# A change to a kernel

A Trainium2 kernel in Tile for eight cores. Each change is traced through the code before it is run; then its result is given, and at the end why.

## The inputs

From the reference program:

~~~python
kernel_name = 'mk_macaron_d1_jaxref_r2_fcdcc5'
_drawn_inputs = setup_float32
def setup_float32(seed: int=0):
    np.random.seed(seed)
    _w = jnp.asarray
    def _L0_attn_setup():
        import jax, jax.numpy as jnp
        import numpy as np
        import math
        B, T, D, H = (2, 1024, 512, 16)
        DH = D // H
        def _rope_tensor(t, dh):
            pos = jnp.arange(t, dtype=jnp.float32)
            angles = pos[:, None] / 10000.0 ** (jnp.arange(0, dh, 2, dtype=jnp.float32) / dh)
            rope = jnp.stack([jnp.cos(angles), jnp.sin(angles)], axis=-1).reshape(t, dh)
            return rope
        def _rotate(x):
            return jnp.stack([-x[..., 1::2], x[..., 0::2]], axis=-1).reshape(x.shape)
        key = jax.random.key(0)
        k1, k2, k3 = jax.random.split(key, 3)
        x = jax.random.normal(k1, (B, T, D), dtype=jnp.float32)
        Wqkv = jax.random.normal(k2, (3 * D, D), dtype=jnp.float32) * 0.02
        bqkv = jnp.zeros((3 * D,), dtype=jnp.float32)
        Wproj = jax.random.normal(k3, (D, D), dtype=jnp.float32) * 0.02
        bproj = jnp.zeros((D,), dtype=jnp.float32)
        return {'x': x, 'Wqkv': Wqkv, 'bqkv': bqkv, 'Wproj': Wproj, 'bproj': bproj}
    _L0_attn_in = _L0_attn_setup()
    def _L0_ffn_setup():
        import jax, jax.numpy as jnp
        import numpy as np
        D_MODEL = 512
        M = 64
        INNER = 16
        key = jax.random.key(0)
        ks = jax.random.split(key, 9)
        def init(k, shape, fan_in):
            bound = 1.0 / np.sqrt(fan_in)
            return jax.random.uniform(k, shape, jnp.float32, -bound, bound)
        x = jax.random.normal(ks[0], (16, 2048, D_MODEL), dtype=jnp.float32)
        Win = init(ks[1], (D_MODEL, M), D_MODEL)
        bin_ = init(ks[2], (M,), D_MODEL)
        W1 = init(ks[3], (M, INNER), 1)
        b1 = init(ks[4], (M, INNER), 1)
        W2 = init(ks[5], (M, INNER), INNER)
        b2 = init(ks[6], (M,), INNER)
        Wout = init(ks[7], (M, D_MODEL), M)
        bout = init(ks[8], (D_MODEL,), M)
        return {'x': x, 'Win': Win, 'bin_': bin_, 'W1': W1, 'b1': b1, 'W2': W2, 'b2': b2, 'Wout': Wout, 'bout': bout}
    _L0_ffn_in = _L0_ffn_setup()
    _d = {'L0_attn_x': _L0_attn_in['x'], 'L0_attn_Wqkv': _L0_attn_in['Wqkv'], 'L0_attn_bqkv': _L0_attn_in['bqkv'], 'L0_attn_Wproj': _L0_attn_in['Wproj'], 'L0_attn_bproj': _L0_attn_in['bproj'], 'L0_ffn_Win': _L0_ffn_in['Win'], 'L0_ffn_bin_': _L0_ffn_in['bin_'], 'L0_ffn_W1': _L0_ffn_in['W1'], 'L0_ffn_b1': _L0_ffn_in['b1'], 'L0_ffn_W2': _L0_ffn_in['W2'], 'L0_ffn_b2': _L0_ffn_in['b2'], 'L0_ffn_Wout': _L0_ffn_in['Wout'], 'L0_ffn_bout': _L0_ffn_in['bout']}
    _x0 = _d['L0_attn_x']
    _d['L0_attn_x'] = jax.random.normal(jax.random.fold_in(jax.random.key(0), 1), (4, 2048, 512), dtype=_x0.dtype)
    del _x0
    return _d
def setup_float32(seed=0):
    import zlib
    import numpy as np
    out = dict(_drawn_inputs(seed))
    spreads = {'L0_attn_bqkv': (0.0, 0.1), 'L0_attn_bproj': (0.0, 0.1)}
    factors = {'L0_ffn_bin_': 8.0}
    for name, (base, spread) in spreads.items():
        noise = np.random.default_rng([zlib.crc32(name.encode()), seed]).standard_normal(out[name].shape)
        drawn = base * np.exp(spread * noise) if base else spread * noise
        out[name] = jnp.asarray(drawn.astype(out[name].dtype))
    for name, factor in factors.items():
        out[name] = (out[name] * factor).astype(out[name].dtype)
    return out
def setup_inputs():
    return {k: jnp.asarray(v).astype(jnp.bfloat16) for k, v in setup_float32(0).items()}
~~~

## The kernel

This version passes the check below.

~~~python
import ml_dtypes
import numpy as np
from concourse import mybir
from concourse.libnrt import (
    TRN2_NUM_CORES_PER_NODE,
    PhysicalAddress,
    get_dma_mask_from_physical,
    logical_to_physical_core_id,
)
F32 = mybir.dt.float32
BF16 = mybir.dt.bfloat16
ACT = mybir.ActivationFunctionType
OP = mybir.AluOpType
POOL = mybir.EngineType.Pool
D = 512
H = 16
DH = 32
NG = 4
NQ = 4
CW = 256
LT = 1024
VW = 33
S_BUFS = 3
W_BUFS = 1
LOW = 2.0 ** -60
LEAD = 5
def input_shard_spec():
    return {"L0_attn_x": (("core_a", "core_b"), None, None)}
def _tables():
    d = np.arange(DH)
    c = np.arange(LT)
    rope = np.zeros((2, 128, 2, LT), np.float32)
    mask = np.zeros((2, 128, 2, 64), np.float32)
    i = np.arange(64)
    for r in range(2):
        t = 128 * (c // 64) + 64 * r + c % 64
        ang = t[None, :] / 10000.0 ** ((d - d % 2)[:, None] / DH)
        tab = np.where((d % 2)[:, None] == 0, np.cos(ang), np.sin(ang))
        rope[r, :, 0] = np.tile(tab, (4, 1))
        rope[r, :, 1] = np.tile(1.0 - tab, (4, 1))
        own = (i[:, None] <= i[None, :]).astype(np.float32)
        other = np.full((64, 64), float(r))
        mask[r, 0:64, 0], mask[r, 64:128, 0] = other, own
        mask[r, 0:64, 1], mask[r, 64:128, 1] = own, other
    rot = np.zeros((128, 128), np.float32)
    for k in range(0, 128, 2):
        rot[k + 1, k] = -1.0
        rot[k, k + 1] = 1.0
    ones = np.zeros((128, 128), np.float32)
    ones[0] = 1.0
    const = np.stack([np.eye(128, dtype=np.float32), rot, ones], 1)
    causal = np.zeros((2, 128, 2, 4, 128), np.float32)
    for r in range(2):
        for j in range(2):
            query = (256 * j + 128 * (np.arange(128) // 64) + 64 * r + np.arange(128) % 64)
            for m in range(4):
                halves = (r, 1 - r) if m % 2 == 0 else (1 - r, r)
                key = np.concatenate([128 * m + 64 * w + i for w in halves])
                causal[r, :, j, m] = np.where(key[None] <= query[:, None], 0.0, -3e38)
    return (x.astype(ml_dtypes.bfloat16) for x in (rope, mask, const, causal))
def kernel(tc, ins, outs):
    nc = tc.nc
    ins = {k: v[tuple(slice(None) for _ in v.shape)] for k, v in ins.items()}
    x_in = ins["L0_attn_x"]
    out = outs[0][:, :, :]
    rope_np, mask_np, const_np, causal_np = _tables()
    rope_d = nc.inline_tensor(rope_np, name="rope_tab")
    mask_d = nc.inline_tensor(mask_np, name="mask_tab")
    causal_d = nc.inline_tensor(causal_np, name="causal_tab")
    const_d = nc.inline_tensor(const_np, name="const_tab")
    nc.scalar.preload_act_table_set("natural_log_exp_and_others")
    from contextlib import ExitStack
    with ExitStack() as es:
        cp = es.enter_context(tc.sbuf_pool(name="cp", bufs=1))
        wp = es.enter_context(tc.sbuf_pool(name="wp", bufs=2))
        early_stack = ExitStack()
        ep = early_stack.enter_context(tc.sbuf_pool(name="ep", bufs=1))
        ps_e = early_stack.enter_context(tc.psum_pool(name="ps_e", bufs=8))
        krecv = [cp.tile([128, NG, CW], BF16, name=f"krecv{q}") for q in range(NQ)]
        vE = [cp.tile([128, 2, H * VW], BF16, name=f"vE{q}") for q in range(NQ)]
        vO = [cp.tile([128, 2, H * VW], BF16, name=f"vO{q}") for q in range(NQ)]
        recv = [
            nc.dram_tensor(f"recv{q}", [4, 512, D], BF16)[:, :, :] for q in range(NQ)
        ]
        again = [
            nc.dram_tensor(f"again{q}", [4, 512, D], BF16)[:, :, :] for q in range(NQ)
        ]
        bads = cp.tile([128, 8, 32], BF16, name="bads")
        shared = [t[:] for t in (*krecv, *vE, *vO)] + recv + again + [bads[:]]
        cc = es.enter_context(
            tc.collective(
                replica_groups=[list(range(8))], shared_outs=shared, sems=2 * NQ + 3
            )
        )
        pid = nc.sync.partition_id()
        r = pid % 2
        const = cp.tile([128, 3, 128], BF16, name="const")
        ident, rotp, onesrow = const[:, 0, :], const[:, 1, :], const[:, 2, :]
        xv = x_in[0].rearrange("(n a w i) d -> w a i n d", n=2 * NQ, a=2, w=2, i=64)
        xall = cp.tile([128, NQ, 2, D], BF16, name="xall")
        xt = [xall[:, q] for q in range(NQ)]
        win = cp.tile([128, 4, 128], BF16, name="win")
        w1 = cp.tile([64, 16], BF16, name="w1")
        w2r = cp.tile([8, 128], BF16, name="w2r")
        brow = ep.tile([1, 1792], BF16, name="brow")
        exw = cp.tile([128, 8 * 128], BF16, name="exw")
        gw = cp.tile([128, 8, 128], BF16, name="gw")
        wout = cp.tile([128, D], BF16, name="wout")
        bprow = cp.tile([128, D], BF16, name="bprow")
        wq_sb = ep.tile([128, 12, D], BF16, name="wq_sb")
        wpr_sb = ep.tile([128, 4, D], BF16, name="wpr_sb")
        rope = cp.tile([128, 2, LT], BF16, name="rope")
        mask = cp.tile([128, 2, 64], BF16, name="mask")
        eps = cp.tile([128, 1], F32, name="eps")
        def load_x(lo, hi):
            for a in range(2):
                nc.sync.dma_start(
                    out=xall[64 * a : 64 * a + 64].rearrange("p q j d -> p (q j) d")[
                        :, 2 * lo : 2 * hi
                    ],
                    in_=xv[bass_ds(r, 1), a, :, 2 * lo : 2 * hi].rearrange(
                        "w i n d -> (w i) n d"
                    ),
                )
        nc.vector.memset(wout[:], 0.0)
        nc.vector.memset(brow[:, 1536:1792], 0.0)
        nc.vector.memset(brow[:, 1600:1601], 1.0)
        nc.vector.memset(brow[:, 1728:1729], 1.0)
        nc.vector.memset(exw[:], 0.0)
        nc.vector.memset(gw[:], 0.0)
        nc.vector.memset(win[:, :, 64:128], 0.0)
        nc.vector.memset(eps[:], 1e-5)
        nc.vector.memset(bprow[:], 0.0)
        load_x(0, 1)
        nc.scalar.dma_start(out=const[:], in_=const_d[:, :, :])
        nc.scalar.dma_start(
            out=win[:, :, 0:64],
            in_=ins["L0_ffn_Win"].rearrange("(k p) m -> p k m", p=128),
        )
        nc.gpsimd.dma_start(out=w1[:], in_=ins["L0_ffn_W1"])
        nc.gpsimd.dma_start(
            out=w2r[:], in_=ins["L0_ffn_W2"].flatten().rearrange("(k p) -> k p", p=128)
        )
        nc.gpsimd.dma_start(out=brow[:, 1536:1600], in_=ins["L0_ffn_bin_"].unsqueeze(0))
        nc.gpsimd.dma_start(out=brow[:, 1664:1728], in_=ins["L0_ffn_b2"].unsqueeze(0))
        nc.scalar.dma_start(out=wout[0:64, :], in_=ins["L0_ffn_Wout"])
        nc.scalar.dma_start(out=wout[64:65, :], in_=ins["L0_ffn_bout"].unsqueeze(0))
        wqv = ins["L0_attn_Wqkv"].rearrange("(k p) d -> p k d", p=128)
        load_x(1, 2)
        nc.sync.dma_start(out=wq_sb[:, 0:6], in_=wqv[:, 0:6])
        nc.sync.dma_start(
            out=brow[:, 0:1536].rearrange("o (c n d) -> o c n d", c=3, d=DH),
            in_=ins["L0_attn_bqkv"].rearrange("(n c d) -> c n d", c=3, d=DH).unsqueeze(0),
        )
        nc.sync.dma_start(out=wq_sb[:, 6:12], in_=wqv[:, 6:12])
        nc.sync.dma_start(
            out=rope[:], in_=rope_d[bass_ds(r, 1)].rearrange("w p k c -> (w p) k c")
        )
        nc.sync.dma_start(
            out=mask[:], in_=mask_d[bass_ds(r, 1)].rearrange("w p k c -> (w p) k c")
        )
        load_x(2, NQ)
        nc.sync.dma_start(
            out=wpr_sb[:], in_=ins["L0_attn_Wproj"].rearrange("(k p) d -> p k d", p=128)
        )
        nc.sync.dma_start(out=bprow[0:1, :], in_=ins["L0_attn_bproj"].unsqueeze(0))
        causal = cp.tile([128, 2, 512], BF16, name="causal")
        nc.sync.dma_start(
            out=causal[:],
            in_=causal_d[bass_ds(r, 1)].rearrange("w p j m c -> (w p) j (m c)"),
        )
        nc.gpsimd.affine_select(
            exw[0:64, :].rearrange("p (m i) -> p m i", i=16),
            w1[:].unsqueeze(1).broadcast_to([64, 64, 16]),
            pattern=[[-1, 64], [0, 16]],
            compare_op=OP.is_equal,
            fill=0.0,
            base=0,
            channel_multiplier=1,
        )
        nc.gpsimd.dma_start(
            out=exw[64:65, :], in_=ins["L0_ffn_b1"].flatten().unsqueeze(0)
        )
        early = [True]
        flip = [0]
        late = {}
        def bank(dt=F32):
            n = 512 if dt == F32 else 1024
            if not late:
                return ps_e.tile([128, n], dt, name="wk")[:]
            if early[0]:
                return late["s"].tile([128, 2 * n], dt, name="sc")[:, 0:n]
            return late["p"].tile([128, n], dt, name="wk")[:]
        def evac(dst, src):
            if early[0]:
                flip[0] += 1
            if early[0] and flip[0] % 2:
                nc.scalar.copy(dst, src)
            else:
                nc.vector.tensor_copy(dst, src)
        bias_f = cp.tile([128, 2], F32, name="bias_f")
        bias_s, bias_g = bias_f[:, 0:1], bias_f[:, 1:2]
        w2c = cp.tile([128, 8], BF16, name="w2c")
        bqk = cp.tile([128, 2, NG], F32, name="bqk")
        bv = cp.tile([128, H, DH], BF16, name="bv")
        wt = cp.tile([128, 3, 4, D], BF16, name="wt")
        wpt = cp.tile([128, 4, D], BF16, name="wpt")
        def small_weights():
            pb = bank()
            for k in range(2):
                nc.tensor.matmul(
                    pb[:, k : k + 1], lhsT=brow[:, 1536 + 128 * k : 1664 + 128 * k],
                    rhs=onesrow[0:1, 0:1], start=True, stop=True, skip_group_check=True,
                )
            nc.vector.tensor_copy(bias_f[:], pb[:, 0:2])
            w2p = ps_e.tile([128, 1024], BF16, name="wk")
            nc.tensor.transpose(w2p[:, 0:8], w2r[:], ident[0:8, 0:8])
            nc.vector.tensor_copy(w2c[:], w2p[:, 0:8])
            nc.gpsimd.affine_select(
                gw[:, :, 0:64],
                w2c[:].unsqueeze(2).broadcast_to([128, 8, 64]),
                pattern=[[128, 8], [-16, 64]],
                compare_op=OP.is_ge,
                fill=0.0,
                base=0,
                channel_multiplier=1,
            )
            nc.gpsimd.affine_select(
                gw[:, :, 0:64],
                gw[:, :, 0:64],
                pattern=[[-128, 8], [16, 64]],
                compare_op=OP.is_ge,
                fill=0.0,
                base=15,
                channel_multiplier=-1,
            )
            yield True
            nc.vector.tensor_scalar(wout[:], wout[:], 0.5, None, op0=OP.mult)
            yield True
        def biases():
            pb = bank()
            for k in range(8):
                nc.tensor.matmul(
                    pb[:, k : k + 1], lhsT=brow[:, 128 * k : 128 * k + 128],
                    rhs=onesrow[0:1, 0:1], start=True, stop=True, skip_group_check=True,
                )
            nc.vector.tensor_copy(bqk[:].rearrange("p c g -> p (c g)"), pb[:, 0:8])
            yield True
            pb = bank()
            nc.tensor.matmul(
                pb[:, 0:512], lhsT=onesrow[0:1, :], rhs=brow[:, 1024:1536],
                start=True, stop=True,
            )
            nc.scalar.copy(bv[:].rearrange("p h d -> p (h d)"), pb[:, 0:512])
            yield True
        def transpose_weights():
            for g in range(NG):
                for kd in range(4):
                    p = bank(BF16)
                    for e in range(3):
                        nc.tensor.transpose(
                            p[:, 128 * e : 128 * e + 128],
                            wq_sb[:, 3 * g + e, 128 * kd : 128 * kd + 128],
                            ident,
                        )
                    nc.scalar.copy(
                        wt[:, :, kd, 128 * g : 128 * g + 128].rearrange(
                            "p c (h d) -> p h c d", h=4
                        ),
                        p[:, 0:384].rearrange("p (h c d) -> p h c d", h=4, c=3),
                    )
                    yield True
        def transpose_wproj():
            for kd in range(4):
                p = bank(BF16)
                for k in range(4):
                    nc.tensor.transpose(
                        p[:, 128 * k : 128 * k + 128],
                        wpr_sb[:, k, 128 * kd : 128 * kd + 128],
                        ident,
                    )
                evac(wpt[:, kd, :], p[:, 0:512])
                yield True
        def stats(src):
            st = wp.tile([128, 2, 6], F32, name="st")
            mv = wp.tile([128, 2, 2], F32, name="mv")
            rs = wp.tile([128, 2], F32, name="rs")
            def tile(j):
                nc.vector.bn_stats(st[:, j], src[:, j])
                nc.vector.bn_aggr(mv[:, j], st[:, j])
            return tile, mv, rs
        def layernorm_t(src, xT, sts=None, js=(0, 1)):
            if sts is None:
                sts = stats(src)
                sts[0](0)
                sts[0](1)
            _, mv, rs = sts
            yield False
            ts = slice(js[0], js[-1] + 1)
            nc.scalar.activation(rs[:, ts], mv[:, ts, 1], ACT.Ln, bias=eps[:])
            nc.scalar.activation(rs[:, ts], rs[:, ts], ACT.Exp, scale=-0.5)
            yield False
            xh = wp.tile([128, 2, D], BF16, name="xh")
            for j in js:
                if early[0] and j:
                    nb = wp.tile([128, 1], F32, name="nb")
                    nc.vector.scalar_tensor_tensor(
                        nb[:], mv[:, j, 0:1], -1.0, rs[:, j : j + 1],
                        op0=OP.mult, op1=OP.mult,
                    )
                    nc.scalar.activation(
                        xh[:, j], src[:, j], ACT.Identity, bias=nb[:],
                        scale=rs[:, j : j + 1],
                    )
                else:
                    nc.vector.tensor_scalar(
                        xh[:, j], src[:, j], mv[:, j, 0:1], rs[:, j : j + 1],
                        op0=OP.subtract, op1=OP.mult,
                    )
            yield False
            yield from transposed(xh, xT, js)
        def transposed(xh, xT, js=(0, 1)):
            p = None
            for j in js:
                if early[0] or j == js[0]:
                    p = bank(BF16)
                o = 0 if early[0] else 512 * (j - js[0])
                for kd in range(4):
                    nc.tensor.transpose(
                        p[:, o + 128 * kd : o + 128 * kd + 128],
                        xh[:, j, 128 * kd : 128 * kd + 128],
                        ident,
                    )
                if early[0]:
                    evac(
                        xT[:, :, 128 * j : 128 * j + 128],
                        p[:, 0:512].rearrange("p (k c) -> p k c", k=4),
                    )
            if not early[0]:
                n = len(js)
                nc.vector.tensor_copy(
                    xT[:, :, 128 * js[0] : 128 * js[0] + 128 * n].rearrange(
                        "p k (j c) -> p j k c", j=n
                    ),
                    p[:, 0 : 512 * n].rearrange("p (j k c) -> p j k c", j=n, k=4),
                )
            yield True
        def ffn(xT, res, dst, sts=None, js=(0, 1)):
            w = 128 * len(js)
            cs = slice(128 * js[0], 128 * js[0] + w)
            p = bank()
            for kd in range(4):
                nc.tensor.matmul(
                    p[:, 0:w], lhsT=win[:, kd, :], rhs=xT[:, kd, cs],
                    start=kd == 0, stop=kd == 3,
                )
            sT = wp.tile([128, CW], BF16, name="sT")
            add_bias(sT[:, cs], p[:, 0:w], bias_s)
            yield True
            hT = wp.tile([128, 8, CW], BF16, name="hT")
            n = 512 // w
            for k in range(0, 8, n):
                p = bank()
                for e in range(n):
                    nc.tensor.matmul(
                        p[:, w * e : w * e + w],
                        lhsT=exw[:, 128 * (k + e) : 128 * (k + e) + 128],
                        rhs=sT[:, cs], start=True, stop=True,
                    )
                dsth = hT[:, k : k + n, cs]
                srch = p[:, 0:512].rearrange("p (e c) -> p e c", e=n)
                if early[0] and (k // n) % 2:
                    nc.scalar.activation(dsth, srch, ACT.Relu)
                else:
                    nc.vector.tensor_scalar(dsth, srch, 0.0, None, op0=OP.max)
                yield True
            p = bank()
            for k in range(8):
                nc.tensor.matmul(
                    p[:, 0:w], lhsT=gw[:, k, :], rhs=hT[:, k, cs],
                    start=k == 0, stop=k == 7,
                )
            gT = wp.tile([128, CW], BF16, name="gT")
            add_bias(gT[:, cs], p[:, 0:w], bias_g)
            yield True
            for j in js:
                p = bank()
                fold = early[0] and j == 1 and res.dtype == BF16
                nc.tensor.matmul(
                    p[:, 0:D], lhsT=gT[:, 128 * j : 128 * j + 128], rhs=wout[:],
                    start=True, stop=not fold,
                )
                if fold:
                    nc.tensor.matmul(
                        p[:, 0:D], lhsT=ident, rhs=res[:, j], start=False, stop=True
                    )
                    nc.scalar.copy(dst[:, j], p[:, 0:D])
                else:
                    nc.vector.tensor_tensor(dst[:, j], p[:, 0:D], res[:, j], op=OP.add)
                if sts is not None:
                    sts[0](j)
                yield True
        def add_bias(dst, src, bias):
            if early[0]:
                nc.scalar.activation(dst, src, ACT.Identity, bias=bias)
            else:
                nc.vector.tensor_scalar(dst, src, bias, None, op0=OP.add)
        x1 = [cp.tile([128, 2, D], F32, name=f"x1_{q}") for q in range(NQ)]
        qT = [cp.tile([128, NG, CW], BF16, name=f"qT{q}") for q in range(NQ)]
        kT = [cp.tile([128, NG, CW], BF16, name=f"kT{q}") for q in range(NQ)]
        vown = [cp.tile([128, 2, H, VW], BF16, name=f"vown{q}") for q in range(NQ)]
        kall = [cp.tile([128, NG, 4, 128], BF16, name=f"kall{q}") for q in range(NQ)]
        for q in range(NQ):
            nc.vector.memset(vown[q][:, :, :, 32:33], 1.0)
        def qk(q, xT, c, dstT):
            xT = xT() if callable(xT) else xT
            cs = slice(CW * q, CW * q + CW)
            for g0 in range(0, NG, 2):
                raw = wp.tile([128, 2, CW], BF16, name="raw")
                p = bank()
                for e in range(2):
                    g = g0 + e
                    for kd in range(4):
                        nc.tensor.matmul(
                            p[:, CW * e : CW * e + CW],
                            lhsT=wt[:, c, kd, 128 * g : 128 * g + 128],
                            rhs=xT[:, kd, :], start=kd == 0, stop=kd == 3,
                        )
                for e in range(2):
                    add_bias(
                        raw[:, e], p[:, CW * e : CW * e + CW],
                        bqk[:, c, g0 + e : g0 + e + 1],
                    )
                yield True
                t1 = wp.tile([128, 2, CW], BF16, name="t1")
                (nc.vector if early[0] else nc.gpsimd).tensor_tensor(
                    t1[:], raw[:],
                    rope[:, 0, cs].unsqueeze(1).broadcast_to([128, 2, CW]),
                    op=OP.mult,
                )
                pr = bank()
                nc.tensor.matmul(
                    pr[:, 0:512], lhsT=rotp,
                    rhs=raw[:].rearrange("p e c -> p (e c)"), start=True, stop=True,
                )
                t2 = wp.tile([128, 2, CW], BF16, name="t2")
                nc.vector.tensor_tensor(
                    t2[:], pr[:, 0:512].rearrange("p (e c) -> p e c", e=2),
                    rope[:, 1, cs].unsqueeze(1).broadcast_to([128, 2, CW]),
                    op=OP.mult,
                )
                yield True
                nc.vector.tensor_tensor(
                    dstT[:, g0 : g0 + 2, :], t1[:], t2[:], op=OP.add
                )
        def vproj(q, xT):
            xT = xT() if callable(xT) else xT
            for j in range(2):
                p = bank()
                for kd in range(4):
                    nc.tensor.matmul(
                        p[:, 0:D], lhsT=xT[:, kd, 128 * j : 128 * j + 128],
                        rhs=wt[:, 2, kd, :], start=kd == 0, stop=kd == 3,
                    )
                nc.vector.tensor_tensor(
                    vown[q][:, j, :, 0:32],
                    p[:, 0:D].rearrange("p (h d) -> p h d", d=DH),
                    bv[:], op=OP.add,
                )
                yield True
        NODE = TRN2_NUM_CORES_PER_NODE
        def send(q):
            ksrc = kT[q][:].rearrange("p g c -> p (g c)")
            kdst = krecv[q][:].rearrange("p g c -> p (g c)")
            vsrc = vown[q][:].rearrange("p j h e -> p (j h e)")
            for arm in tc.SwitchCoreId([POOL], n=NODE):
                peer = int(arm) ^ 1
                pa = PhysicalAddress.from_phys(peer)
                m = get_dma_mask_from_physical(int(arm), peer)
                for dst, src in (
                    (kdst, ksrc),
                    (vE[q][64:128].rearrange("p j e -> p (j e)"), vsrc[0:64]),
                    (vO[q][0:64].rearrange("p j e -> p (j e)"), vsrc[64:128]),
                ):
                    cc.remote_dma(
                        dst, src, remote_sem=cc.sems[q], pid=pa.pnc, routing_id=pa.rid,
                        dma_engine_mask=m,
                    )
            nc.sync.dma_start(
                out=vE[q][0:64].rearrange("p j e -> p (j e)"), in_=vsrc[0:64]
            )
            nc.sync.dma_start(
                out=vO[q][64:128].rearrange("p j e -> p (j e)"), in_=vsrc[64:128]
            )
        def kcopy(q, own):
            for a in range(2):
                dst = kall[q][:].rearrange("p g (j a) s -> p g j a s", a=2)[:, :, :, a]
                src = kT[q] if own else krecv[q]
                src = src[:].rearrange("p g (j a i) -> p g j a i", j=2, a=2)[:, :, :, a]
                lo = 64 * (a if own else 1 - a)
                nc.vector.tensor_copy(dst[:, :, :, lo : lo + 64], src)
        def arrive(q):
            cc.wait_inc(
                cc.sems[q], 48, acquire=[krecv[q][:], vE[q][:], vO[q][:]]
            )
            kcopy(q, False)
        SC = DH ** -0.5
        pidx = [0]
        def units(q, js):
            m = 4 * q
            if len(js) == 2:
                res = [
                    [(2 * i, 0, 256, 0), (2 * i + 1, 0, 256, 256)] for i in range(2 * q)
                ]
                res.append([(m + 1, 64, 192, 0), (m, 0, 256, 192)])
                res.append([(m + 3, 192, 64, 0), (m + 2, 128, 128, 64)])
                return res
            c = 128 * js[0]
            res = [
                [(4 * i + k, c, 128, 128 * k) for k in range(4)] for i in range(q)
            ]
            m += 2 * js[0]
            last = [(m + 1, c + 64, 64, 0), (m, c, 128, 64)]
            if js[0]:
                last += [(m - 2, c, 128, 192), (m - 1, c, 128, 320)]
            return [last] + res
        ysb = {}
        rden = {}
        def vblock(m, h):
            t = vE if m % 2 == 0 else vO
            return t[m // 4][:, (m % 4) // 2, VW * h : VW * h + VW]
        def scores(q, g, u, piece):
            width = sum(s[2] for s in u)
            pt = ptile[pidx[0] % NP]
            pidx[0] += 1
            tiles = [late["s"].tile([128, 2, 512], F32, name="sc") for _ in range(2)]
            for m, c0, w, off in u:
                for h in range(4):
                    nc.tensor.matmul(
                        tiles[h // 2][:, h % 2, off : off + w],
                        lhsT=kall[m // 4][32 * h : 32 * h + 32, g, m % 4, :],
                        rhs=qT[q][32 * h : 32 * h + 32, g, c0 : c0 + w],
                        start=True, stop=True,
                    )
            if width > 256:
                piece()
            for pr in range(2):
                nc.scalar.activation(
                    pt[:, 2 * pr : 2 * pr + 2, 64 : 64 + width],
                    tiles[pr][:, :, 0:width], ACT.Exp, scale=SC,
                )
            if u[0][0] >= 4 * q:
                b = u[1][3]
                dia = pt[:, :, 64 : 64 + 2 * b].rearrange("p h (b c) -> p h b c", b=2)
                dia = dia[:, :, :, 0:64]
                nc.gpsimd.tensor_tensor(
                    dia, dia, mask[:].unsqueeze(1).broadcast_to([128, 4, 2, 64]),
                    op=OP.mult,
                )
            return pt
        accs = {}
        def values(q, js, g, ui, us, pt):
            u = us[ui]
            if ui == 0:
                accs[0] = late["a"].tile([128, 2, 4, VW], F32, name="acc")
                accs[1] = True
            acc = accs[0]
            def holds(tt, c0, w):
                return c0 < 128 * tt + 128 and c0 + w > 128 * tt
            n_last = {}
            for vi, v in enumerate(us):
                for si, (m, c0, w, off) in enumerate(v):
                    for tt in js:
                        if holds(tt, c0, w):
                            n_last[tt] = (vi, si)
            for si, (m, c0, w, off) in enumerate(u):
                for tt in js:
                    if not holds(tt, c0, w):
                        continue
                    lo = 128 * tt - c0
                    for h in range(4):
                        if lo >= 0:
                            st = pt[:, h, 64 + off + lo : 64 + off + lo + 128]
                        else:
                            st = pt[:, h, 0:128]
                        nc.tensor.matmul(
                            acc[:, tt, h, :], lhsT=st, rhs=vblock(m, 4 * g + h),
                            start=accs[1], stop=n_last[tt] == (ui, si),
                            skip_group_check=True,
                        )
                        accs[1] = False
            if ui == len(us) - 1:
                ts = slice(js[0], js[-1] + 1)
                rd = rden[q][:, g, ts]
                nc.vector.reciprocal(rd, acc[:, ts, :, 32:33])
                nc.vector.tensor_tensor(
                    ysb[q][:].rearrange("p t (h d) -> p t h d", h=H)[
                        :, ts, 4 * g : 4 * g + 4, :
                    ],
                    acc[:, ts, :, 0:32], rd.broadcast_to([128, len(js), 4, 32]),
                    op=OP.mult,
                )
        bad = cp.tile([128, 32], BF16, name="bad")
        nc.vector.memset(bad[:], 0.0)
        def check():
            n = 32 * NQ
            good = wp.tile([128, n], F32, name="good")
            cnt = wp.tile([128, 1], F32, name="cnt")
            rd = rden_all[:].rearrange("p q g t h o -> p (q g t h o)")
            nc.vector.tensor_scalar(good[:], rd, LOW, None, op0=OP.is_ge)
            nc.vector.scalar_tensor_tensor(
                good[:], rd, 1.0 / LOW, good[:], op0=OP.is_le, op1=OP.mult
            )
            nc.vector.tensor_reduce(
                cnt[:], good[:], axis=mybir.AxisListType.X, op=OP.add
            )
            nc.vector.tensor_scalar(
                bad[:, 0:1], cnt[:], -1.0, float(n), op0=OP.mult, op1=OP.add
            )
            cc.remote_dma_broadcast_einops(
                bads[:], bad[:], remote_sem=cc.sems[2 * NQ + 1], repeat="R p f -> S p R f"
            )
        def total():
            cc.wait_inc(cc.sems[2 * NQ + 1], 16, acquire=[bads[:]])
            cnt = wp.tile([128, 1], F32, name="cnt")
            cntb = wp.tile([128, 1], BF16, name="cntb")
            nc.vector.tensor_reduce(
                cnt[:], bads[:, :, 0], axis=mybir.AxisListType.X, op=OP.add
            )
            nc.vector.tensor_copy(cntb[:], cnt[:])
            p = bank()
            nc.tensor.matmul(
                p[0:1, 0:1], lhsT=cntb[:], rhs=vown[0][:, 0, 0, 32:33],
                start=True, stop=True,
            )
            flag = wp.tile([1, 1], mybir.dt.int32, name="flag")
            nc.vector.tensor_copy(flag[:], p[0:1, 0:1])
            return nc.values_load(
                flag[0:1, 0:1],
                engines=(ENG.PE, ENG.Activation, ENG.DVE, ENG.Pool, ENG.SP),
                min_val=0, max_val=1 << 18,
            )
        def exact_attention(q, js):
            prob, probT = (
                t[:].rearrange("p h c -> p (h c)")[:, 0:2048] for t in ptile[0:2]
            )
            nk = q + 1
            sc = late["s"].tile([128, 2, 512], F32, name="sc")
            wk = late["p"].tile([128, 1024], BF16, name="wk")
            acc = wk[:].bitcast(F32)[:, 0:VW]
            mx = wp.tile([128, NQ], F32, name="mx")
            nm = wp.tile([128, 1], F32, name="nm")
            def score(g, h, tt, c):
                s = sc[:, c % 2]
                nc.tensor.matmul(
                    s, lhsT=qT[q][32 * h : 32 * h + 32, g, 128 * tt : 128 * tt + 128],
                    rhs=kall[c][32 * h : 32 * h + 32, g].rearrange("p m c -> p (m c)"),
                    start=True, stop=True,
                )
                if c == q:
                    nc.vector.tensor_tensor(s, s, causal[:, tt], op=OP.add)
                return s
            for g in range(NG):
                for h in range(4):
                    for tt in js:
                        for c in range(nk):
                            nc.vector.tensor_reduce(
                                mx[:, c : c + 1], score(g, h, tt, c),
                                axis=mybir.AxisListType.X, op=OP.max,
                            )
                        nc.vector.tensor_reduce(
                            nm[:], mx[:, 0:nk], axis=mybir.AxisListType.X, op=OP.max
                        )
                        nc.vector.tensor_scalar(nm[:], nm[:], -SC, None, op0=OP.mult)
                        for c in range(nk):
                            nc.scalar.activation(
                                prob[:, 512 * c : 512 * c + 512], score(g, h, tt, c),
                                ACT.Exp, scale=SC, bias=nm[:],
                            )
                            for m in range(4):
                                nc.tensor.transpose(
                                    wk[:, 128 * m : 128 * m + 128],
                                    prob[:, 512 * c + 128 * m : 512 * c + 128 * m + 128],
                                    ident,
                                )
                            nc.vector.tensor_copy(
                                probT[:, 512 * c : 512 * c + 512], wk[:, 0:512]
                            )
                        for m in range(4 * nk):
                            nc.tensor.matmul(
                                acc, lhsT=probT[:, 128 * m : 128 * m + 128],
                                rhs=vblock(m, 4 * g + h), start=m == 0, stop=m == 4 * nk - 1,
                            )
                        nc.vector.reciprocal(nm[:], acc[:, 32:33])
                        o0 = DH * (4 * g + h)
                        nc.vector.tensor_scalar(
                            ysb[q][:, tt, o0 : o0 + DH], acc[:, 0:32], nm[:], None,
                            op0=OP.mult,
                        )
            for t in ptile[0:2]:
                nc.vector.memset(t[:, :, 0:64], 0.0)
        def finish(q, js=(0, 1), after_y=None):
            yT = wp.tile([128, 4, CW], BF16, name="yT")
            yield from transposed(ysb[q], yT, js)
            x2 = wp.tile([128, 2, D], F32, name="x2")
            sts = stats(x2)
            for j in js:
                p = bank()
                for kd in range(4):
                    nc.tensor.matmul(
                        p[:, 0:D], lhsT=yT[:, kd, 128 * j : 128 * j + 128],
                        rhs=wpt[:, kd, :], start=kd == 0, stop=False,
                    )
                nc.tensor.matmul(
                    p[:, 0:D], lhsT=onesrow, rhs=bprow[:], start=False, stop=True
                )
                nc.vector.tensor_tensor(x2[:, j], p[:, 0:D], x1[q][:, j], op=OP.add)
                sts[0](j)
                yield True
            xT = wp.tile([128, 4, CW], BF16, name="xT")
            if after_y is not None:
                yield from after_y
            yield from layernorm_t(x2, xT, sts, js)
            yield from ffn(xT, x2, ysb[q], None, js)
        def shipped(q, js=(0, 1)):
            yield from finish(q, js)
            gather(q, js)
        ov = out.rearrange("b (q j a w i) d -> b w q a i j d", q=NQ, j=2, a=2, w=2, i=64)
        def gather(q, js):
            collect(((q, js),), recv, cc.sems[NQ + q + (len(js) == 1 and js[0])])
        def collect(parts, recv, sem):
            for arm in tc.SwitchCoreId([POOL], n=4 * NODE):
                me = int(arm) % NODE
                first = arm.logical - arm.logical % 8
                rank = arm.logical % 8
                peer = logical_to_physical_core_id(first, arm.node_id_4, trn_type="TRN2") % NODE
                pa = PhysicalAddress.from_phys(peer)
                acquired = []
                for q, js in parts:
                    o = ysb[q]
                    t = slice(js[0], js[-1] + 1)
                    acquired.append(recv[q][:, 256 * t.start : 256 * t.stop])
                    dst = recv[q][rank // 2].rearrange(
                        "(j a w i) d -> w a i j d", j=2, a=2, w=2
                    )[rank % 2]
                    for a in range(2 if rank else 0):
                        cc.remote_dma(
                            dst[a, :, t], o[64 * a : 64 * a + 64, t], remote_sem=sem,
                            pid=pa.pnc, routing_id=pa.rid, dma_engine_mask=masks8(me, peer),
                        )
                if rank == 0:
                    cc.wait_inc(sem, 7 * 16 * len(parts), acquire=acquired)
            with tc.If(pid == 0):
                for q, js in parts:
                    o = ysb[q]
                    t = slice(js[0], js[-1] + 1)
                    part = recv[q][0].rearrange("(j a w i) d -> w a i j d", j=2, a=2, w=2)[1]
                    for a in range(2):
                        nc.sync.dma_start(
                            out=ov[0, 0, q, a][:, t], in_=o[64 * a : 64 * a + 64, t]
                        )
                    rows = slice(512 * q + 256 * t.start, 512 * q + 256 * t.stop)
                    nc.sync.dma_start(
                        out=out[1:4, rows, :], in_=recv[q][1:4, 256 * t.start : 256 * t.stop]
                    )
                    for a in range(2):
                        nc.sync.dma_start(out=ov[0, 1, q, a][:, t], in_=part[a][:, t])
        def masks8(a, b):
            m, n = get_dma_mask_from_physical(a, b), 0
            for e in range(16):
                if m >> e & 1:
                    n += 1
                    if n > 8:
                        m &= ~(1 << e)
            return m
        rden_all = cp.tile([128, NQ, NG, 2, 4, 1], F32, name="rden")
        for q in range(NQ):
            ysb[q] = cp.tile([128, 2, D], BF16, name=f"ysb{q}")
            rden[q] = rden_all[:, q]
        x1T = {}
        def x1T_(q):
            return lambda: x1T[q]
        def prework_a(q):
            xT = wp.tile([128, 4, CW], BF16, name="xT")
            yield from layernorm_t(xt[q], xT)
            sts = stats(x1[q])
            yield from ffn(xT, xt[q], x1[q], sts)
            x1T[q] = wp.tile([128, 4, CW], BF16, name="x1T")
            yield from layernorm_t(x1[q], x1T[q], sts)
        def prework_k(q):
            yield from qk(q, x1T[q], 1, kT[q])
            yield from vproj(q, x1T[q])
            kcopy(q, True)
            send(q)
        def prework_q(q):
            yield from qk(q, x1T[q], 0, qT[q])
            if q:
                arrive(q)
        def drain(gen):
            for _ in gen:
                pass
        def prework(q):
            yield from prework_a(q)
            yield from prework_k(q)
            yield from prework_q(q)
        def chain(*gens):
            for gen in gens:
                yield from gen
        def together(*gens):
            gens = list(gens)
            while gens:
                for gen in list(gens):
                    try:
                        next(gen)
                    except StopIteration:
                        gens.remove(gen)
        ENG = mybir.EngineType
        es.enter_context(
            tc.manual_schedule(engines={ENG.PE, ENG.Activation, ENG.DVE, ENG.Pool})
        )
        small = small_weights()
        wts = chain(transpose_weights(), biases())
        c0 = chain(prework_a(0), qk(0, x1T_(0), 1, kT[0]), vproj(0, x1T_(0)))
        c1 = prework_a(1)
        for k, _ in enumerate(c0):
            if k < 3:
                next(small, None)
            if k >= 2:
                next(wts, None)
                next(wts, None)
            if k >= LEAD:
                next(c1, None)
        kcopy(0, True)
        send(0)
        q0 = qk(0, x1T[0], 0, qT[0])
        k1 = chain(c1, prework_k(1))
        together(k1, q0)
        drain(transpose_wproj())
        early[0] = False
        early_stack.close()
        lp = es.enter_context(tc.sbuf_pool(name="lp", bufs=1))
        late["s"] = es.enter_context(tc.psum_pool(name="ps_s", bufs=S_BUFS))
        late["a"] = es.enter_context(tc.psum_pool(name="ps_a", bufs=1))
        late["p"] = es.enter_context(tc.psum_pool(name="ps_w", bufs=W_BUFS))
        NP = 5
        ptile = [lp.tile([128, 4, 576], BF16, name=f"pt{k}") for k in range(NP)]
        for t in ptile:
            nc.gpsimd.memset(t[:, :, 0:64], 0.0)
        steps = []
        for q, js in ((0, (0, 1)), (1, (0, 1)), (2, (0, 1)), (3, (0,)), (3, (1,))):
            us = units(q, js)
            for g in range(NG):
                for ui in range(len(us)):
                    steps.append((q, js, g, ui, us))
        pre = {q: prework(q) for q in range(2, NQ)}
        pre[1] = prework_q(1)
        queue = [pre[1], pre[2], pre[3]]
        def slot():
            for gen in list(queue):
                r = next(gen, None)
                if r is None:
                    queue.remove(gen)
                elif r:
                    return
        LAG = 2
        pts = []
        arrive(0)
        for n, (q, js, g, ui, us) in enumerate(steps):
            if g == 0 and ui == 0:
                while q and pre[q] in queue:
                    slot()
            pts.append(scores(q, g, us[ui], slot))
            if n >= LAG:
                m = steps[n - LAG]
                values(*m, pts[n - LAG])
                if m[2] == NG - 1 and m[3] == len(m[4]) - 1:
                    queue.append(shipped(m[0], m[1]))
                if q < 2:
                    slot()
        for n in range(len(steps) - LAG, len(steps)):
            values(*steps[n], pts[n])
        early[0] = True
        queue.append(shipped(3, (1,)))
        k = 0
        while queue:
            for gen in list(queue):
                if next(gen, None) is None:
                    queue.remove(gen)
            k += 1
            if k == 2:
                check()
        with tc.If(total() > 0, preferred_fallthrough_block=False):
            for q in range(NQ):
                exact_attention(q, (0, 1))
                drain(finish(q))
            collect([(q, (0, 1)) for q in range(NQ)], again, cc.sems[2 * NQ + 2])
def bass_ds(start, size):
    import concourse.bass as bass
    return bass.ds(start, size)
~~~

## The check

Each version is built for the chip and then run in the instruction-level simulator with its race detector on. The run must end, and the outputs must be finite and agree with the reference within bounds. A version can fail by a data race, a semaphore race, a deadlock, NaN or inf, wrong values, a read of memory that it has not written, or a refusal by the build. The simulator fills memory that was never written with NaN and refuses most reads of bytes that still belong to an earlier tile. Tile gives a tile its slot at its first write; tiles of one tag take their slots in the order in which the code first writes them, while other ready work may be reordered; a deadlock over slots is found when the kernel is built. The race detector takes semaphore waits and drains, with what follows from them, as order. Queue order serves between TensorE's matmuls and transposes, except in the row-tile case below; on another engine it does not order a compute instruction's write after an earlier compute instruction's read, whatever the distance. It also counts as data races, when nothing orders them, two engines on one PSUM bank and 32-partition quadrant, reads included; two matmuls from different row tiles of one tiling mode into one bank and quadrant; and two Pool instructions in which different Q7 cores both read or both write the same 16 partitions, the cores being counted from each operand's start partition. A wait on an engine's compute instruction covers its earlier compute instructions. Most reads of SBUF or PSUM bytes last written under another tensor's name are refused, padding included.

## Change 1, to the kernel above

~~~diff
--- before.py
+++ after.py
@@ -282,9 +282,9 @@
                 evac(wpt[:, kd, :], p[:, 0:512])
                 yield True
         def stats(src):
-            st = wp.tile([128, 2, 6], F32, name="st")
-            mv = wp.tile([128, 2, 2], F32, name="mv")
-            rs = wp.tile([128, 2], F32, name="rs")
+            st = wp.tile([128, 2, 6], F32, name="st", bufs=6)
+            mv = wp.tile([128, 2, 2], F32, name="mv", bufs=6)
+            rs = wp.tile([128, 2], F32, name="rs", bufs=6)
             def tile(j):
                 nc.vector.bn_stats(st[:, j], src[:, j])
                 nc.vector.bn_aggr(mv[:, j], st[:, j])
@@ -300,10 +300,10 @@
             nc.scalar.activation(rs[:, ts], mv[:, ts, 1], ACT.Ln, bias=eps[:])
             nc.scalar.activation(rs[:, ts], rs[:, ts], ACT.Exp, scale=-0.5)
             yield False
-            xh = wp.tile([128, 2, D], BF16, name="xh")
+            xh = wp.tile([128, 2, D], BF16, name="xh", bufs=3)
             for j in js:
                 if early[0] and j:
-                    nb = wp.tile([128, 1], F32, name="nb")
+                    nb = wp.tile([128, 1], F32, name="nb", bufs=4)
                     nc.vector.scalar_tensor_tensor(
                         nb[:], mv[:, j, 0:1], -1.0, rs[:, j : j + 1],
                         op0=OP.mult, op1=OP.mult,
@@ -717,7 +717,7 @@
                 nc.vector.tensor_tensor(x2[:, j], p[:, 0:D], x1[q][:, j], op=OP.add)
                 sts[0](j)
                 yield True
-            xT = wp.tile([128, 4, CW], BF16, name="xT")
+            xT = wp.tile([128, 4, CW], BF16, name="xT", bufs=3)
             if after_y is not None:
                 yield from after_y
             yield from layernorm_t(x2, xT, sts, js)
@@ -781,11 +781,11 @@
         def x1T_(q):
             return lambda: x1T[q]
         def prework_a(q):
-            xT = wp.tile([128, 4, CW], BF16, name="xT")
+            xT = wp.tile([128, 4, CW], BF16, name="xT", bufs=3)
             yield from layernorm_t(xt[q], xT)
             sts = stats(x1[q])
             yield from ffn(xT, xt[q], x1[q], sts)
-            x1T[q] = wp.tile([128, 4, CW], BF16, name="x1T")
+            x1T[q] = wp.tile([128, 4, CW], BF16, name="x1T", bufs=3)
             yield from layernorm_t(x1[q], x1T[q], sts)
         def prework_k(q):
             yield from qk(q, x1T[q], 1, kT[q])
@@ -794,8 +794,6 @@
             send(q)
         def prework_q(q):
             yield from qk(q, x1T[q], 0, qT[q])
-            if q:
-                arrive(q)
         def drain(gen):
             for _ in gen:
                 pass
@@ -833,8 +831,7 @@
         kcopy(0, True)
         send(0)
         q0 = qk(0, x1T[0], 0, qT[0])
-        k1 = chain(c1, prework_k(1))
-        together(k1, q0)
+        together(chain(c1, prework_k(1), prework_q(1)), q0, prework_a(2))
         drain(transpose_wproj())
         early[0] = False
         early_stack.close()
@@ -852,9 +849,8 @@
             for g in range(NG):
                 for ui in range(len(us)):
                     steps.append((q, js, g, ui, us))
-        pre = {q: prework(q) for q in range(2, NQ)}
-        pre[1] = prework_q(1)
-        queue = [pre[1], pre[2], pre[3]]
+        pre = {2: chain(prework_k(2), prework_q(2)), 3: prework(3)}
+        queue = [pre[2], pre[3]]
         def slot():
             for gen in list(queue):
                 r = next(gen, None)
@@ -866,17 +862,16 @@
         pts = []
         arrive(0)
         for n, (q, js, g, ui, us) in enumerate(steps):
-            if g == 0 and ui == 0:
-                while q and pre[q] in queue:
+            if g == 0 and ui == 0 and js[0] == 0 and q:
+                while q in pre and pre[q] in queue:
                     slot()
+                arrive(q)
             pts.append(scores(q, g, us[ui], slot))
             if n >= LAG:
                 m = steps[n - LAG]
                 values(*m, pts[n - LAG])
                 if m[2] == NG - 1 and m[3] == len(m[4]) - 1:
                     queue.append(shipped(m[0], m[1]))
-                if q < 2:
-                    slot()
         for n in range(len(steps) - LAG, len(steps)):
             values(*steps[n], pts[n])
         early[0] = True
~~~

### Trace

1. The diff, hunk by hunk.
 - `stats`: tags `st`, `mv`, `rs` go from 2 slots to 6.
 - `layernorm_t`: `xh` gets 3 slots, `nb` 4.
 - `finish` and `prework_a`: `xT` gets 3 slots at both sites; `x1T` gets 3. `yT`, `x2`, `sT`, `hT`, `gT`, `raw`, `t1`, `t2` stay at the pool's 2.
 - `prework_q`: `arrive(q)` is removed.
 - Early phase: `prework_q(1)` and `prework_a(2)` join `together`, in the `ps_e` phase.
 - `pre` and `queue` become `pre[2]` (k and q parts only) and `pre[3]`.
 - Step loop: `arrive(q)` moves to the start of q = 1, 2, 3; the extra `slot()` for `q < 2` is removed.

2. Space. Three extra 2048-byte tiles (`xh`, `xT`, `x1T`) and small statistics come to about 6.5 KB. `cp` is about 132,252 bytes, `wp` about 48,128 plus roughly 1 KB of small tiles, and `lp` 5·4608 = 23,040: near 204,400 against about 212,992. That leaves over 8 KB, more than the early phase's smaller `ep` needs.

3. Early phase: can three generators exhaust a ring? Each `bank()` of `ffn`, `qk` and `transposed` is filled and evacuated before the next `yield`, so none of the eight `ps_e` banks is held across one. `raw` is held by at most the chain's `qk` and `q0`. `sT`, `hT`, `gT` are held by `c1` and `prework_a(2)`, two holders. `x1T` has 0, 1 and 2 in 3 slots. `xt[2]` comes from `load_x(2, NQ)` and is written under `xall`, the same name. Closed.

4. `arrive` moved: does any reader of `krecv`, `vE`, `vO` or the other core's half of `kall` precede it? `scores` for q reads `kall[m // 4]` with m // 4 ≤ q, after `arrive(q)` at that q's first step; `js[0] == 0` makes it once for q = 3. Each semaphore's 48 is awaited once. For q = 3 the `while` drains `pre[3]` first, so `kT`, `qT` and `send(3)` precede it. Closed.

5. Removed `slot()` calls: how far along are the `shipped` generators at the end? Beside the `while`, only `piece()` remains, called for width > 256. Calls: q = 0 has 4 (448 wide, not 192), q = 1 has 3·4 = 12, q = 2 has 5·4 = 20, (3,(0,)) has 12, (3,(1,)) has 16. A `slot()` stops at the first True; a False hands on to the next generator.

6. Running it. `pre[2]` yields True 4 + 2 + 4 = 10 times: slots 1–10. Slots 11–13: `pre[3]` gives its three Falses, and `shipped(0)` emits `yT`, then both `x2` halves. Slots 14–22: `pre[3]`'s transpose and ffn (1 + 1 + 4 + 1 + 2 = 9 Trues). Slots 23–25: its second layernorm's Falses; `shipped(0)` passes its own three Falses and `shipped(1)` emits `yT`, `x2`, `x2`. Slots 26–36: `pre[3]`'s last 11 Trues. Slot 36 is the last of q = 2.

7. q = 3. The `while` slot ends `pre[3]` and gives `shipped(0)` its first of 9 remaining Trues. Of the 28 `piece` slots, 1–8 finish `shipped(0)`; 9–11 are `shipped(1)`'s Falses, with `shipped(2)` emitting `yT`, `x2`, `x2`; 12–20 finish `shipped(1)`; 21–23 are `shipped(2)`'s Falses, with `shipped(3,(0,))` (appended at step 65, after slot 14) emitting `yT`, `x2` and its first False; 24–28 give `shipped(2)` five of its nine Trues: transpose, `sT`, three `hT` groups. Through this point at most two `x2` tiles are live: when `shipped(2)` writes its own at slot 10, `shipped(0)` is finished, and when `shipped(3,(0,))` writes at slot 22, `shipped(1)` is.

8. The closing loop: `for gen in list(queue): if next(gen, None) is None` steps all three in turn: `shipped(2)`, `shipped(3,(0,))`, `shipped(3,(1,))`.
 - Round 1: last `hT` group; a False; the third's `yT`.
 - Round 2: `gT`; `xh` of (3,(0,)); the third's `nc.vector.tensor_tensor(x2[:, j], p[:, 0:D], x1[q][:, j], op=OP.add)`.
 - Rounds 3 and 4: `shipped(2)` does `nc.vector.tensor_tensor(dst[:, j], p[:, 0:D], res[:, j], op=OP.add)` with `res` its `x2`. It is F32, so `fold` is false and VectorE does the reading.

9. Are there two or three live `x2` tiles in round 2? `x2 = wp.tile([128, 2, D], F32, name="x2")` has 2 slots. `shipped(2)`'s tile is still to be read in rounds 3 and 4; that of (3,(0,)) is still to be read by its layernorm and ffn. The third tile's first write finds no free slot and must wait for one of these releases. Both lie behind reads that VectorE issues later in the code. `tc.manual_schedule(engines={ENG.PE, ENG.Activation, ENG.DVE, ENG.Pool})` names VectorE, whose order is thus taken as written, and the Trainium skill's VectorE queue is strict FIFO. The write waits for a read queued behind it: a cycle.

10. Would the earlier version meet the same cycle? There, 22 further `slot()` calls ran for `q < 2`. Counting the same way: 10 slots in q = 0 and 28 in q = 1; `pre[1]` takes 4, `pre[2]` ends at slot 31, and `pre[3]` at 51. `shipped(0)` has five of nine Trues when q = 3 begins. Of the 28 slots there, 4 finish it, 5–7 are Falses, 8–16 finish `shipped(1)`, 17–19 are Falses, and 20–28 give `shipped(2)` all nine. Its last `x2` read then precedes the closing loop, and only two tiles are live. The count agrees with a passing version with nothing to spare; the new one is four Trues short.

11. Other two-slot tags in the closing loop: `yT` of (3,(0,)) is already consumed, so `yT` has room. The enlarged `st`, `mv`, `rs`, `xh` and `xT` hold three users. None of these enlargements touches `x2`.

12. Weighing. Space, arrival order and the early interleave close. The `x2` ring does not: its third live tile is fixed by the traced order, so the cycle should be found when the kernel is built, before any simulated access. The remaining doubt is whether the manual schedule really holds VectorE to written order, since its definition is not printed. The forecast is a deadlock over the slots of `x2`.

Verdict before the run: it deadlocks (chance of passing: 8 in 100).

### Result

The version deadlocked.

~~~text
concourse.bass_interp.DeadlockException: Deadlock detected!
Tile x2_7317 (needed by I-7327, InstTensorTensor from kernel.py::717) is waiting for a slot of tag 'x2' (without tag= or offset=, a tile's tag is its name) of pool 'wp' (bufs=2); all of that tag's slots are held by x2_5480, x2_6969.
Tile sc_7347 (needed by I-7348, InstMatmult from kernel.py::389) is waiting for a slot of tag 'sc' (without tag= or offset=, a tile's tag is its name) of pool 'ps_s' (bufs=3); all of that tag's slots are held by sc_7321, sc_7337, sc_7340.
If the tiles on a line above must be live at the same time, raise bufs= for their tag or give some of them another tag.
Core 0, ins I-7328, InstBNStats from kernel.py::289 deadlocked waiting for instruction I-7327, InstTensorTensor from kernel.py::717 to complete in instruction I-7328
Core 0, ins I-7329, InstBNStatsAggregate from kernel.py::290 deadlocked waiting for instruction I-7328, InstBNStats from kernel.py::289 to complete in instruction I-7329
Core 0, ins I-7332, InstTensorScalarPtr from kernel.py::610 deadlocked waiting for instruction I-7329, InstBNStatsAggregate from kernel.py::290 to start in instruction I-7332
Core 0, ins I-7333, InstTensorScalarPtr from kernel.py::611 deadlocked waiting for instruction I-7332, InstTensorScalarPtr from kernel.py::610 to complete in instruction I-7333
Core 0, ins I-7334, InstTensorReduce from kernel.py::614 deadlocked waiting for instruction I-7333, InstTensorScalarPtr from kernel.py::611 to complete in instruction I-7334
Core 0, ins I-7335, InstTensorScalarPtr from kernel.py::617 deadlocked waiting for instruction I-7334, InstTensorReduce from kernel.py::614 to complete in instruction I-7335
Core 0, ins I-7336, InstRemoteDMABroadcastHostgenTriggerAnt from kernel.py::620 deadlocked waiting for instruction I-7335, InstTensorScalarPtr from kernel.py::617 to complete in instruction I-7336
[cut]
~~~

## Trying a fix

Step 9 found this fault: x2_7317, needed by I-7327 at line 717, waits because x2_5480 and x2_6969 hold both `x2` slots of `wp`. The `sc` line likely follows from the stalled VectorE. The repair must supply a third `x2` slot.

~~~diff
--- before.py
+++ after.py
@@ -703,5 +703,5 @@
             yT = wp.tile([128, 4, CW], BF16, name="yT")
             yield from transposed(ysb[q], yT, js)
-            x2 = wp.tile([128, 2, D], F32, name="x2")
+            x2 = wp.tile([128, 2, D], F32, name="x2", bufs=3)
             sts = stats(x2)
             for j in js:
~~~

At most three `shipped` generators are live in the closing loop, so three slots let the third write proceed. The slot adds 4,096 bytes: about 204,700 becomes 208,800, under about 212,800. In that loop `sT`, `hT` and `gT` are released before their third user, and each `sc` bank is evacuated before the next `yield`. The remaining risk is a fault of the moved `arrive` or early interleave that the deadlock hid; a pass is likely. Chance of passing: 88 in 100.

The patched version passed the check.

The pass confirms that a third `x2` slot ends the deadlock, and that no further fault shows in the check; the patched version was not run on a chip. The patch cures the fault and keeps the whole change, at 4,096 more bytes. The cause's "must supply a third `x2` slot" is too strong: by the count, restoring `if q < 2:` with its `slot()` would also serve.

## Why change 1 failed

The rule, from the code and the message: a tile gets its slot at its first write, and when all of its tag's slots are held, that write waits for the last use of a tile that holds one; here those last uses are reads that come later in VectorE's order, which `tc.manual_schedule` fixes. In the first kernel the 22 extra `slot()` calls let `shipped(2)` finish within q = 3's slots.

On a chip. The build stops while the instructions are being ordered, so no program exists and nothing reaches a chip.

The trace in hindsight. The forecast was right. Steps 6 to 9 decided it, and recounted, their counts hold, as do step 10's for the first kernel (slots 31 and 51, four Trues more than the changed version) and, roughly, the byte sums of step 2. Four side remarks are false, and none changes the forecast. Step 2: `ep` needs 19,968 bytes, not less than 8 KB; it fits because `lp`, with 23,040, is opened only after `ep` is closed. Step 3: `c1`'s 16 yields are spent in its 17 calls before `together`, so `prework_a(2)` alone holds `sT`, `hT` and `gT` there. Step 9: the layernorm of (3,(0,)) makes its last read of `x2` in round 2 before the third write, so only the ffn's read is still to come. Step 10: the first kernel has two Trues to spare, since rounds 1 and 2 each step `shipped(2)` before the third write; the changed version is four Trues behind it, and so two short of what the `x2` ring needs. The doubt in step 12, whether the manual schedule holds VectorE to written order, is settled by the deadlock: `check()`'s first VectorE instruction waits for an earlier one merely "to start". The trace did not foresee the `sc` line, which is likely a consequence; the patched version, with `sc` left at three slots, passed.

To carry over. When a change removes or moves the calls that advance interleaved generators, count each generator's remaining steps at every hand-over, and check that a tag's tiles live at once fit its `bufs`, given that on an engine whose order `tc.manual_schedule` fixes, a first write that finds no free slot deadlocks if the slots free only after reads queued behind it.
